# A change to a kernel

A Trainium2 kernel in raw Bass. Each change is traced through the code before it is run; then its result is given, and at the end why.

## The inputs

From the reference program:

~~~python
kernel_name = 'mk_seq_postln_d1_jaxref_r8_f053d9'
~~~

The reference program's inputs, by name, type and shape:

~~~text
L0_attn_q: float32 [4, 512, 128]
L0_attn_Wq: float32 [128, 128]
L0_attn_Wk: float32 [128, 128]
L0_attn_Wv: float32 [128, 128]
L0_attn_Wo: float32 [128, 128]
L0_attn_bo: float32 [128]
L0_ffn_Wqkv: float32 [6, 128, 3072]
L0_ffn_q_scale: float32 [6, 64]
L0_ffn_k_scale: float32 [6, 64]
L0_ffn_Wo: float32 [6, 1024, 128]
L0_ffn_ln_g: float32 [6, 128]
L0_ffn_ln_b: float32 [6, 128]
L0_ffn_W1: float32 [6, 128, 682]
L0_ffn_b1: float32 [6, 682]
L0_ffn_W2: float32 [6, 341, 128]
L0_ffn_b2: float32 [6, 128]
~~~

## The kernel

This version passes the check below. Parts that the changes do not touch are left out, as marked.

~~~python
from contextlib import ExitStack
import math
import numpy as np
import concourse.bass as bass
from concourse import mybir
F32 = mybir.dt.float32
BF16 = mybir.dt.bfloat16
F16 = mybir.dt.float16
U16 = mybir.dt.uint16
ALU = mybir.AluOpType
ACT = mybir.ActivationFunctionType
AX = mybir.AxisListType
P = 128
B, L, C = 4, 512, 128
TPB = L // P
TPL = B * TPB
LN_EPS = 1e-5
XW = L + 8
AH, AD = 16, 8
AROWS = 64 + 36
SLOPE_PARTS = [1 if (h + 1) * 8 % AH == 0 else 2 for h in range(AH)]
STEPS = 4 * 3
DEPTH = 6
TILES = DEPTH * TPL
HEADS, DH = 16, 64
INNER = HEADS * DH
PAIRS = HEADS // 2
WIN = 32
WPT = P // WIN
FF = int(C * 4 * 2 / 3)
FCH = -(-FF // P)
BIAS = 2 * FF + FCH * P
FFN_COLS = BIAS + 2 * FCH + 3
# ... lines 34 to 39 stand in the diff
STEPS_ALL = QUARTERS + 9
def alibi_attention(nc, args, state, first_weights):
    x, eye, wqkvT, woT, bo, q_const, k_const, relu_const, slope_const = args
    x_shift, x1_tok, ident, identb, halfneg, eps = state
    with ExitStack() as ctx:
        def sb(name, shape, dt=F32):
            return ctx.enter_context(nc.sbuf_tensor(name, shape, dt))
        def sem(name):
            return ctx.enter_context(nc.semaphore(name))
        w_sb = sb("a_w", [P, 3 * C])
# ... lines 50 to 53 left out
        qT = sb("a_qT", [AROWS, AH, L], BF16)
        kT = sb("a_kT", [AROWS, AH, L], BF16)
        q_tok = sb("a_q_tok", [P, TPB, AH, 64], BF16)
        k_tok = sb("a_k_tok", [P, TPB, AH, 64], BF16)
        qkv = sb("a_qkv", [P, TPL, 3 * C])
        factor = sb("a_factor", [P, 3])
        scaled = sb("a_scaled", [P, 2, TPB, C])
        rest = sb("a_rest", [P, 2, TPB, C])
        v_ext = sb("a_v_ext", [P, TPB, AH, 32])
        xT = sb("a_xT", [P, 2, TPB, P])
        negmax = sb("a_negmax", [P, TPB, 4])
        m_rest = sb("a_m_rest", [P, TPB, 4])
        m_tok = sb("a_m_tok", [P, TPB, 3, 4], BF16)
        mT = sb("a_mT", [12, L], BF16)
        prob = sb("a_prob", [P, 2, 4, L])
        oT = sb("a_oT", [P, L])
# ... lines 70 to 72 left out
        total = sb("a_total", [P, TPB, P])
        stats = sb("a_stats", [P, TPB, 6])
        mv = sb("a_mv", [P, TPB, 2])
        rstd = sb("a_rstd", [P, TPB])
        x1 = sb("a_x1", [P, TPB, P])
        max_bank = [ctx.enter_context(nc.psum_tensor(f"a_max{i}", [P, L], F32)) for i in range(2)]
# ... lines 79 to 85 stand in the diff
            sem, ["a_turnq_mm", "a_turnk_mm", "a_qT_ok", "a_kT_ok", "a_p1_mm", "a_max_ok", "a_m_ok", "a_m_mm",
                  "a_mT_ok", "a_mrow_ok"])
        sT_mm, exp_ok, o_mm, oT_ok, back_mm, rden_ok, o_ok, oc_mm, oc_ok, y_mm = map(
            sem, ["a_sT_mm", "a_exp_ok", "a_o_mm", "a_oT_ok", "a_back_mm", "a_rden_ok", "a_o_ok", "a_oc_mm", "a_oc_ok",
                  "a_y_mm"])
# ... lines 91 to 116 stand in the diff
            sp.dma_start(kT[64:AROWS].bitcast(U16), k_const).then_inc(loaded, 16)
# ... lines 118 to 186 stand in the diff
                last.then_inc(back_mm, 1)
            def project(b):
                if b:
                    pe.wait_ge(xT_ok, b)
                for t in range(TPB):
                    last = pe.matmul(misc[:, t, :], x1_tok[:, b * TPB + t, :], ident[:], start=True, stop=True,
                                     is_transpose=True)
                last.then_inc(xT_mm, 1)
                pe.wait_ge(xT_ok, b + 1)
                if b:
                    pe.wait_ge(qkv_ok, 2 * b)
# ... lines 198 to 288 stand in the diff
                return act.activation(out, in_, ACT.Copy)
            def turned_x(b):
                act.wait_ge(xT_mm, b + 1)
                if b > 1:
                    act.wait_ge(qkv_mm, b - 1)
                copy(xT[:, b % 2], misc[:]).then_inc(xT_ok, 1)
# ... lines 295 to 334 stand in the diff
            pool.memset(halfneg[:], -0.5)
            pool.memset(eps[:], LN_EPS)
            pool.memset(factor[:, 0:1], float(AD) ** -0.5)
            pool.memset(factor[:, 1:3], 1.0)
# ... lines 339 to 498 stand in the diff
    return to, wqkv[layer][:, at:at + INNER // 2].rearrange("p (q d) -> p q d", d=DH)
def fold_values(nc, wqkv, wo, wv_in, wo_in, loaded, wvo, ident):
    with ExitStack() as ctx:
        wvT = ctx.enter_context(nc.sbuf_tensor("wvT", [P, 2, PAIRS, P], F32))
        turned = ctx.enter_context(nc.psum_tensor("v_turned", [P, PAIRS, P], F32))
        folded = [ctx.enter_context(nc.psum_tensor(f"v_folded{a}", [P, PAIRS, P], F32)) for a in range(2)]
        turn_mm, wvT_ok, fold_mm, even_ok, odd_ok = (
            ctx.enter_context(nc.semaphore(n)) for n in ("v_turn_mm", "wvT_ok", "fold_mm", "wvo_even_ok", "wvo_odd_ok"))
# ... lines 507 to 517 left out
            def turn(l):
                pe.wait_ge(loaded[l % STAGED], 48 * (l // STAGED + 1))
                if l:
                    pe.wait_ge(wvT_ok, l)
                for p in range(PAIRS):
                    last = pe.matmul(turned[:, p, :], wv_in[:, l % STAGED, p * P:(p + 1) * P], ident[:], start=True, stop=True, is_transpose=True)
                last.then_inc(turn_mm, 1)
# ... lines 525 to 538 left out
        def _(act):
            for l in range(DEPTH):
# ... lines 541 to 544 left out
                if l:
                    act.wait_ge(fold_mm, l)
                    act.activation(wvo[:, l - 1, 0:HEADS:2, :], folded[0][:], ACT.Copy).then_inc(even_ok, 1)
            act.wait_ge(fold_mm, DEPTH)
            act.activation(wvo[:, DEPTH - 1, 0:HEADS:2, :], folded[0][:], ACT.Copy).then_inc(even_ok, 1)
        @block.vector
        def _(dve):
            for l in range(DEPTH):
                dve.wait_ge(fold_mm, l + 1)
                dve.tensor_copy(wvo[:, l, 1:HEADS:2, :], folded[1][:]).then_inc(odd_ok, 1)
def projection_block(wqk, wqkv, layer, part, half):
    to = wqk[:, layer % 2, part, half, :].rearrange("p (h d) -> p h d", d=DH // 2)
# ... lines 557 to 565 stand in the diff
        def ps(name, shape):
            return ctx.enter_context(nc.psum_tensor(name, shape, F32))
        def sem(name):
            return ctx.enter_context(nc.semaphore(name))
# ... lines 570 to 578 stand in the diff
        sumk = sb("sumk", [P, L])
        sumq = sb("sumq", [P, L])
        rk = sb("rk", [P, L])
        rq = sb("rq", [P, 2, TPB * GH])
        rq_sum = sb("rq_sum", [P, TPB * GH])
# ... lines 584 to 593 left out
        prob = sb("prob", [P, 2, TPB * GH, 2 * WIN])
# ... lines 595 to 604 left out
        xnT = sb("xnT", [P, L])
        hid = sb("hid", [P, FCH, L])
        bank_a = ps("bank_a", [P, 2, L])
# ... lines 608 to 614 stand in the diff
            sem, ["xk_mm", "xt_mm", "xnT_mm", "gate_mm", "lin_mm", "ff_mm"])
        sqk_ok, sqq_ok, lnk_ok, rk_ok, lnq_ok, rq_ok, exp_ok, z01_ok, z23_ok, xk_ok, xnT_ok, gelu_ok = map(
            sem, ["sqk_ok", "sqq_ok", "lnk_ok", "rk_ok", "lnq_ok", "rq_ok", "exp_ok", "z01_ok", "z23_ok", "xk_ok",
                  "xnT_ok", "gelu_ok"])
        sqk0_ok, sqq0_ok, pk2_ok, pq2_ok = map(sem, ["sqk0_ok", "sqq0_ok", "pk2_ok", "pq2_ok"])
        pk_ok, pq_ok, floor_ok, den_ok, rden_ok, pT_ok, mask_ok, max_ok, floorq_ok, lower_ok = map(
            sem, ["pk_ok", "pq_ok", "floor_ok", "den_ok", "rden_ok", "pT_ok", "mask_ok", "max_ok", "floorq_ok", "lower_ok"])
        xa_ok, xf_ok, bn_ok, mv_ok, xn_ok, hid_ok = map(sem, ["xa_ok", "xf_ok", "bn_ok", "mv_ok", "xn_ok", "hid_ok"])
        sumk_ok, sumq_ok, rotk_ok, kfin_ok, qfin_ok, pn_ok, eps_ok, rstd_ok = map(
            sem, ["sumk_ok", "sumq_ok", "rotk_ok", "kfin_ok", "qfin_ok", "pn_ok", "eps_ok", "rstd_ok"])
        kpad_in, qpair_in, prev_in = sem("kpad_in"), sem("qpair_in"), sem("prev_in")
        def after(eng, s, n, each=1):
# ... lines 627 to 638 left out
        def cols(u, lo=0, hi=P, shift=0):
            at = (u % B) * XW + shift
            return x_shift[lo:hi, at:at + L]
        def tile_cols(u, t):
            at = (u % B) * XW + t * P
            return x_shift[:, at:at + P]
# ... lines 645 to 659 stand in the diff
                        sp.dma_start(*projection_block(wqk_sb, wqkv, layer, part, half)).then_inc(qk_loaded, 16)
            def step(s):
                n = s
                layer, left = divmod(s - 4 * B - LAG_FF - 2, 16)
                if left == 0 and 0 <= layer < DEPTH - 1:
                    after(sp, xf_ok, B * layer + B - 1)
                    sp.dma_start(ffn_sb[:], ffn[layer + 1]).then_inc(ffn_loaded, 16)
                if quarter(n):
                    after(sp, qfin_ok, n)
                    after(sp, s_mm, n - 1)
                    for p in range(2):
                        for half in range(2):
                            sp.dma_start(qpair[64 * half:64 * half + 64, p, :],
                                         qfin[64 * p:64 * p + 64, half, :]).then_inc(qpair_in, 16)
                    after(sp, kfin_ok, n)
                    for hh in range(GH):
                        p, e = hh // 2, hh % 2
                        for half in range(2):
                            to = 64 * half + 32 * e
                            sp.dma_start(kpad[to:to + 32, p, e, WIN:WIN + L],
                                         kfin[32 * hh:32 * hh + 32, half, :]).then_inc(kpad_in, 16)
                u = rows_at(s)
                if u is not None:
                    after(sp, xk_ok, u)
                    after(sp, z_mm, 4 * (u - 2) + 3)
                    sp.dma_start(xk_prev[WIN:P, u % 2], xk_own[0:P - WIN, u % 2]).then_inc(prev_in, 16)
                    sp.dma_start(xk_prev[0:WIN, u % 2, 1:TPB], xk_own[P - WIN:P, u % 2, 0:TPB - 1]).then_inc(prev_in, 16)
                layer, left = divmod(s, 16)
                if left == 2 and layer + 1 < DEPTH:
                    after(sp, q_mm, 16 * layer - 1)
                    load_projection(layer + 1)
# ... lines 691 to 713 left out
            def project_out(n):
                u, g = divmod(n, GROUPS)
                for hh in range(GH):
                    last = pe.matmul(bank_y[:].rearrange("p (t w q) -> p t w q", w=WPT, q=WIN),
                                     wvo[:, layer_of(u), GH * g + hh, :],
                                     zT[:, n % 2, :, :, hh, :].rearrange("p w t q -> p t w q"),
                                     start=(g == 0 and hh == 0), stop=(g == GROUPS - 1 and hh == GH - 1),
                                     skip_group_check=True)
                last.then_inc(y_mm, 1)
            def scores(n):
                for t in range(TPB):
                    for p in range(2):
                        for w in range(WPT):
                            at = t * P + w * WIN
                            c = (t % 2) * 2 * P + p * P
                            last = pe.matmul(bank_z[WIN * w:WIN * w + WIN, t // 2, c:c + P],
                                             qpair[:, p, at:at + WIN],
                                             kpad[:, p, :, at:at + 2 * WIN], start=True, stop=True,
                                             skip_group_check=True)
                last.then_inc(s_mm, 1)
# ... lines 734 to 737 left out
            def turn(out, tiles, mm):
                for t in range(TPB):
                    last = pe.matmul(out[:, t * P:(t + 1) * P], tiles(t), ident[:], start=True, stop=True,
                                     is_transpose=True)
                last.then_inc(mm, 1)
# ... lines 743 to 825 left out
            def copy(out, in_):
                return act.activation(out, in_, ACT.Copy)
# ... lines 828 to 1048 left out
        def sb(name, shape, dt=F32):
            return ctx.enter_context(nc.sbuf_tensor(name, shape, dt))
        def sem(name):
            return ctx.enter_context(nc.semaphore(name))
        feat = sb("feat", [P, TPB, P])
        total = sb("total", [P, TPB, P])
# ... lines 1055 to 1058 left out
        turned = ctx.enter_context(nc.psum_tensor("f_turned", [P, TPB, P], F32))
        feat_ok, turn_mm, sum_ok, bn_ok, mv_ok, eps_ok, rstd_ok, y_ok, stored = map(
            sem, ["feat_ok", "turn_mm", "sum_ok", "f_bn_ok", "f_mv_ok", "f_eps_ok", "f_rstd_ok", "f_y_ok", "stored"])
# ... lines 1062 to 1118 left out
    half = np.arange(0, DH, 2, dtype=np.float32)
# ... lines 1120 to 1127 left out
    rows = np.stack([cos * scale, sin * scale, cos * inv, sin * inv]).astype(np.float32)
# ... lines 1129 to 1132 left out
    ok = (j >= i) & (j <= i + WIN)
# ... lines 1134 to 1139 left out
        part = (a.astype(np.float32).view(np.uint32) & np.uint32(0xFFFF0000)).view(np.float32)
# ... lines 1141 to 1155 left out
        for part in three_parts(slope * inside):
# ... lines 1157 to 1160 left out
        for part in three_parts(np.broadcast_to(slope, (AH, L))):
# ... lines 1162 to 1168 left out
    high = value.astype(np.float16)
# ... lines 1170 to 1172 left out
def attention_then_local_layers(nc, A, out):
    with ExitStack() as ctx:
        def sb(name, shape, dt=F32):
            return ctx.enter_context(nc.sbuf_tensor(name, shape, dt))
        ident = sb("ident", [P, P])
        identb = sb("identb", [P, P], BF16)
        halfneg = sb("halfneg", [P, HEADS])
        eps = sb("eps", [P, TPB])
        wqk_sb = sb("wqk_sb", [P, 2, 2, 2, INNER // 2])
        ffn_sb = sb("ffn_sb", [P, FFN_COLS])
# ... lines 1183 to 1185 left out
        qk_loaded, ffn_loaded = (ctx.enter_context(nc.semaphore(n)) for n in ("qk_loaded", "ffn_loaded"))
        vo_loaded = [ctx.enter_context(nc.semaphore(f"vo{k}_loaded")) for k in range(STAGED)]
        first_weights = []
        for k in range(STAGED):
            first_weights += [(*value_half(wv_in, k, A["wqkv"], k, a), vo_loaded[k]) for a in range(2)]
            first_weights += [(wo_in[:, k], A["wo"][k], vo_loaded[k])]
        for part in range(2):
# ... lines 1193 to 1198 stand in the diff
                             A["relu_const"], A["slope_const"]), (x_shift, x1_tok, ident, identb, halfneg, eps),
                        first_weights)
# ... lines 1201 to 1208 stand in the diff
        return np.concatenate([a[:, DH // 2:], a[:, :DH // 2]], -1)
    a = {"x": i["L0_attn_q"]}
    a["a_wqkv"] = np.concatenate([i[n].T for n in ("L0_attn_Wq", "L0_attn_Wk", "L0_attn_Wv")], 1)
    a["a_wo"] = i["L0_attn_Wo"].T
    a["a_bo"] = i["L0_attn_bo"].reshape(1, C)
    wqkv = i["L0_ffn_Wqkv"]
# ... lines 1215 to 1222 left out
    columns = [i[n][:, :, None] for n in ("L0_ffn_b2", "L0_ffn_ln_g", "L0_ffn_ln_b")]
# ... lines 1224 to 1236 left out
    A = {n[3:]: nc.dram_tensor(n, v.shape, mybir.dt.from_np(v.dtype), kind="ExternalInput").ap()
         for n, v in arrays.items()}
# ... lines 1239 to 1242 left out
~~~

## The check

Each version is built for the chip and then run in the instruction-level simulator with its race detector on. The run must end, and the outputs must be finite and agree with the reference within bounds. A version can fail by a data race, a semaphore race, a deadlock, NaN or inf, wrong values, a read of memory that it has not written, or a refusal by the build. The simulator fills memory that was never written with NaN and refuses most reads of bytes that still belong to an earlier tile.

## Change 1, to the kernel above

~~~diff
--- before.py
+++ after.py
@@ -34,6 +34,7 @@
 STAGED = 3
 GH = 4
 GROUPS = HEADS // GH
+AG = B * 4
 UNITS = DEPTH * B
 QUARTERS = UNITS * GROUPS
 LAG_FF = 7
@@ -79,7 +80,8 @@
         sT_bank = ctx.enter_context(nc.psum_tensor("a_sT", [P, 4, L], F32))
         o_bank = ctx.enter_context(nc.psum_tensor("a_o", [P, L], F32))
         misc = ctx.enter_context(nc.psum_tensor("a_misc", [P, TPB, P], F32))
-        loaded, boot, k_zero, step_ok = sem("a_loaded"), sem("a_boot"), sem("a_k_zero"), sem("a_step_ok")
+        rows_in, loaded = sem("a_rows_in"), sem("a_loaded")
+        boot, k_zero, step_ok = sem("a_boot"), sem("a_k_zero"), sem("a_step_ok")
         xT_mm, xT_ok, qkv_mm, qkv_ok, v_ok, split_ok, cut_ok, chain = map(
             sem, ["a_xT_mm", "a_xT_ok", "a_qkv_mm", "a_qkv_ok", "a_v_ok", "a_split_ok", "a_cut_ok", "a_chain"])
         turnq_mm, turnk_mm, qT_ok, kT_ok, p1_mm, max_ok, m_ok, m_mm, mT_ok, mrow_ok = map(
@@ -91,26 +93,17 @@
         sum_ok, res_ok, bn_ok, mv_ok, eps_ok, rstd_ok, x1_ok, x1T_mm, xw_ok = map(
             sem, ["a_sum_ok", "a_res_ok", "a_bn_ok", "a_mv_ok", "a_eps_ok", "a_rstd_ok", "a_x1_ok", "a_x1T_mm",
                   "a_xw_ok"])
-        def upto(eng, s, b, per_batch, count):
-            n = b * per_batch + count
-            if isinstance(n, int) and n <= 0:
-                return
-            eng.wait_ge(s, n)
-        def run(batch, eng, tail):
-            batch(0, False, True)
-            with eng.Fori(1, B - 1) as b:
-                batch(b, True, True)
-            batch(B - 1, True, False)
-            if tail is not None:
-                tail(B - 1)
+        def upto(eng, s, n):
+            if n > 0:
+                eng.wait_ge(s, n)
         def rows(b):
-            return x1_tok[:, bass.ds(b * TPB, TPB), :]
+            return x1_tok[:, b * TPB:(b + 1) * TPB, :]
         block = ctx.enter_context(nc.Block())
         @block.sync
         def _(sp):
-            sp.dma_start(ident[:], eye).then_inc(loaded, 16)
-            sp.dma_start(x1_tok[:], x.rearrange("b (t p) c -> p (b t) c", p=P)).then_inc(loaded, 16)
-            sp.dma_start(w_sb[:], wqkvT).then_inc(loaded, 16)
+            sp.dma_start(ident[:], eye).then_inc(rows_in, 16)
+            sp.dma_start(x1_tok[:], x.rearrange("b (t p) c -> p (b t) c", p=P)).then_inc(rows_in, 16)
+            sp.dma_start(w_sb[:], wqkvT).then_inc(rows_in, 16)
             sp.dma_start(wo_sb[:], woT).then_inc(loaded, 16)
             sp.dma_start(bo_sb[:], bo.broadcast_to([P, C])).then_inc(loaded, 16)
             sp.dma_start(qT[64:AROWS].bitcast(U16), q_const).then_inc(loaded, 16)
@@ -118,69 +111,84 @@
             sp.dma_start(relu_sb[:].bitcast(U16), relu_const).then_inc(loaded, 16)
             sp.dma_start(slope_sb[:].bitcast(U16), slope_const).then_inc(loaded, 16)
             for to, weights, arrived in first_weights:
-                sp.dma_start(to, weights).then_inc(arrived, 16)
-            def batch(b, behind, ahead):
-                for g in range(4):
-                    upto(sp, mT_ok, b, 4, g + 1)
-                    for piece in range(3):
-                        sp.dma_start(qT[48 + piece:49 + piece, 4 * g:4 * g + 4, :], mT[4 * piece:4 * piece + 4, :]
-                                     ).then_inc(mrow_ok, 16)
-            run(batch, sp, None)
-            sp.wait_ge(mrow_ok, B * 4 * 3 * 16)
+                sp.dma_start(to, weights, allow_slow_non_contiguous=True).then_inc(arrived, 16)
+            for G in range(AG):
+                g = G % 4
+                upto(sp, mT_ok, G + 1)
+                for piece in range(3):
+                    sp.dma_start(qT[48 + piece:49 + piece, 4 * g:4 * g + 4, :], mT[4 * piece:4 * piece + 4, :]
+                                 ).then_inc(mrow_ok, 16)
+            sp.wait_ge(mrow_ok, AG * 3 * 16)
         @block.tensor
         def _(pe):
-            def first_pass(b, g, units):
+            def first_pass(G, units):
+                upto(pe, qT_ok, turned[0])
+                upto(pe, kT_ok, turned[0])
                 for unit in units:
-                    i, h, u = unit // 4, 4 * g + unit % 4, 16 * g + unit
-                    upto(pe, max_ok, b, 64, u - 1)
+                    i, h, u = unit // 4, 4 * (G % 4) + unit % 4, 16 * G + unit
+                    upto(pe, max_ok, u - 1)
                     out = max_bank[u % 2]
                     pe.matmul(out[:], qT[:, h, i * P:(i + 1) * P], kT[:, h, :], start=True, stop=True)
                     for piece in range(SLOPE_PARTS[h]):
                         last = pe.matmul(out[:, i * P:(i + 1) * P], relu_sb[:, 0, :], slope_sb[:, h, piece, :],
                                          start=False, stop=True, skip_group_check=True)
                     last.then_inc(p1_mm, 1)
-            def turn_maxima(b, g):
-                upto(pe, m_ok, b, 4, g + 1)
-                if g == 0:
-                    upto(pe, sum_ok, b, 1, 0)
-                elif g == 1:
-                    upto(pe, mT_ok, b, 4, 1)
-                    upto(pe, xw_ok, b, 1, 0)
-                else:
-                    upto(pe, o_ok, b, 4, g - 1)
+                    issued[0] = u + 1
+            def turn(G):
+                if G % 4 == 0:
+                    upto(pe, split_ok, 2 if G == 0 else 4 + 2 * (G // 4))
+                if G == 1:
+                    upto(pe, split_ok, 4)
+                upto(pe, max_ok, issued[0])
+                for tok, bank, mm, ok in ((q_tok, max_bank[0], turnq_mm, qT_ok), (k_tok, max_bank[1], turnk_mm, kT_ok)):
+                    upto(pe, ok, G)
+                    for k in range(2):
+                        p = 2 * (G % 4) + k
+                        for t in range(TPB):
+                            last = pe.matmul(bank[:].bitcast(BF16)[:, (4 * k + t) * P:(4 * k + t + 1) * P],
+                                             tok[:, t, 2 * p:2 * p + 2, :].rearrange("p h n -> p (h n)"), identb[:],
+                                             start=True, stop=True, is_transpose=True)
+                    last.then_inc(mm, 1)
+                turned[0] = G + 1
+            def turn_maxima(G):
+                b = G // 4
+                upto(pe, m_ok, G + 1)
+                upto(pe, o_ok, G - 1)
+                if G % 4 == 1:
+                    upto(pe, sum_ok, b)
+                if G % 4 == 2:
+                    upto(pe, xw_ok, b)
                 for t in range(TPB):
                     last = pe.matmul(misc[0:12, 0:2, :].bitcast(BF16).rearrange("p a n -> p (a n)")[
                         :, t * P:(t + 1) * P],
                         m_tok[:, t].rearrange("p a h -> p (a h)"), identb[:], start=True, stop=True,
                         is_transpose=True)
                 last.then_inc(m_mm, 1)
-            def scores(b, g, j, half):
+            def scores(G, j, half):
                 if j == 0 and half == 0:
-                    pe.wait_ge(mrow_ok, (b * 4 + g + 1) * 48)
-                u = 8 * g + 2 * j + half
-                upto(pe, exp_ok, b, 32, u - 1)
+                    pe.wait_ge(mrow_ok, (G + 1) * 48)
+                upto(pe, exp_ok, 8 * G + 2 * j + half - 1)
                 for n in range(2):
-                    h = 4 * g + 2 * half + n
+                    h = 4 * (G % 4) + 2 * half + n
                     out = sT_bank[:, 2 * half + n, :]
                     pe.matmul(out, kT[:, h, j * P:(j + 1) * P], qT[:, h, :], start=True, stop=True)
                     for piece in range(SLOPE_PARTS[h]):
                         last = pe.matmul(out[:, j * P:(j + 1) * P], relu_sb[:, 1, :], slope_sb[:, h, piece, :],
                                          start=False, stop=True, skip_group_check=True)
                 last.then_inc(sT_mm, 1)
-            def weigh(b, g, j):
-                upto(pe, exp_ok, b, 32, 8 * g + 2 * j + 2)
+            def weigh(G, j):
+                upto(pe, exp_ok, 8 * G + 2 * j + 2)
                 if j == 0:
-                    upto(pe, oT_ok, b, 4, g)
+                    upto(pe, oT_ok, G)
+                    upto(pe, v_ok, G // 4 + 1)
                 for n in range(4):
-                    last = pe.matmul(o_bank[32 * n:32 * n + 32, :], v_ext[:, j, 4 * g + n, :],
+                    last = pe.matmul(o_bank[32 * n:32 * n + 32, :], v_ext[:, j, 4 * (G % 4) + n, :],
                                      prob[:, j % 2, n, :], start=(j == 0), stop=(j == TPB - 1),
                                      skip_group_check=True)
                 last.then_inc(o_mm, 1)
-            def turn_back(b, g):
-                upto(pe, oT_ok, b, 4, g + 1)
-                upto(pe, mT_ok, b, 4, g + 2 if g < 3 else 4)
-                if g == 3:
-                    upto(pe, o_ok, b, 4, 3)
+            def turn_back(G):
+                upto(pe, oT_ok, G + 1)
+                upto(pe, mT_ok, min(G + 2, AG))
                 for t in range(TPB):
                     last = pe.matmul(misc[:, t, :], oT[:, t * P:(t + 1) * P], ident[:], start=True, stop=True,
                                      is_transpose=True)
@@ -198,91 +206,70 @@
                 for t in range(TPB):
                     last = pe.matmul(sT_bank[:, t, 0:3 * C], xT[:, b % 2, t, :], w_sb[:], start=True, stop=True)
                 last.then_inc(qkv_mm, 1)
-            def turn(b, n):
-                if n == 0:
-                    upto(pe, split_ok, b, 2, 2)
-                    upto(pe, max_ok, b, 64, 0)
-                for tok, bank, mm, ok in ((q_tok, max_bank[0], turnq_mm, qT_ok), (k_tok, max_bank[1], turnk_mm, kT_ok)):
-                    upto(pe, ok, b, 4, n)
-                    for k in range(2):
-                        p = 2 * n + k
-                        for t in range(TPB):
-                            last = pe.matmul(bank[:].bitcast(BF16)[:, (4 * k + t) * P:(4 * k + t + 1) * P],
-                                             tok[:, t, 2 * p:2 * p + 2, :].rearrange("p h n -> p (h n)"), identb[:],
-                                             start=True, stop=True, is_transpose=True)
-                    last.then_inc(mm, 1)
             def turn_outputs(b):
-                upto(pe, o_ok, b, 4, 4)
+                upto(pe, o_ok, 4 * b + 4)
                 for t in range(TPB):
                     last = pe.matmul(misc[:, t, :], o_tok[:, t].rearrange("p h d -> p (h d)"), ident[:],
                                      start=True, stop=True, is_transpose=True)
                 last.then_inc(oc_mm, 1)
             def project_out(b):
-                upto(pe, oc_ok, b, 1, 1)
+                upto(pe, oc_ok, b + 1)
                 for t in range(TPB):
                     last = pe.matmul(misc[:, t, :], ocT[:, t, :], wo_sb[:], start=True, stop=True)
                 last.then_inc(y_mm, 1)
             def turn_x1(b):
-                upto(pe, x1_ok, b, 1, 1)
-                upto(pe, sum_ok, b, 1, 1)
+                upto(pe, x1_ok, b + 1)
+                upto(pe, sum_ok, b + 1)
+                upto(pe, o_ok, min(4 * b + 5, AG))
                 for t in range(TPB):
                     last = pe.matmul(misc[:, t, :], x1[:, t, :], ident[:], start=True, stop=True, is_transpose=True)
                 last.then_inc(x1T_mm, 1)
-            def tail(b):
-                turn_back(b, 3)
-                turn_outputs(b)
-                project_out(b)
-                turn_x1(b)
-            def batch(b, behind, ahead):
-                if not behind:
-                    pe.wait_ge(qkv_ok, 2 * B)
-                    for n in range(4):
-                        turn(b, n)
-                upto(pe, qT_ok, b, 4, 4)
-                upto(pe, kT_ok, b, 4, 4)
-                first_pass(b, 0, range(4))
-                if behind:
-                    turn_back(b - 1, 3)
-                first_pass(b, 0, range(4, 8))
-                if behind:
-                    turn_outputs(b - 1)
-                first_pass(b, 0, range(8, 12))
-                if behind:
-                    project_out(b - 1)
-                first_pass(b, 0, range(12, 16))
-                turn_maxima(b, 0)
-                first_pass(b, 1, range(4))
-                for half in range(2):
-                    scores(b, 0, 0, half)
-                if behind:
-                    upto(pe, mT_ok, b, 4, 1)
-                    turn_x1(b - 1)
-                for g in range(4):
-                    for j in range(3):
-                        for half in range(2):
-                            if g < 3:
-                                first_pass(b, g + 1, range(4 * j + 4 + 2 * half, 4 * j + 6 + 2 * half))
-                            scores(b, g, j + 1, half)
-                        if g == 3 and ahead:
-                            turn(b + 1, j)
-                        weigh(b, g, j)
-                        if j == 0 and g:
-                            turn_back(b, g - 1)
-                    if g < 3:
-                        turn_maxima(b, g + 1)
-                    if g < 2:
-                        first_pass(b, g + 2, range(4))
-                    if g == 3 and ahead:
-                        turn(b + 1, 3)
-                    weigh(b, g, 3)
-                    if g < 3:
-                        for half in range(2):
-                            scores(b, g + 1, 0, half)
-            pe.wait_ge(loaded, 16 * 9)
+            def group(G):
+                b, g = divmod(G, 4)
+                for j in range(3):
+                    for half in range(2):
+                        if G + 1 < AG:
+                            first_pass(G + 1, range(4 * j + 4 + 2 * half, 4 * j + 6 + 2 * half))
+                        if j == 1 and half == 1 and G + 2 < AG:
+                            turn(G + 2)
+                        scores(G, j + 1, half)
+                    weigh(G, j)
+                    if j == 0 and G:
+                        turn_back(G - 1)
+                    if j == 1 and g == 0 and b:
+                        turn_outputs(b - 1)
+                    if j == 1 and g == 1 and b:
+                        turn_x1(b - 1)
+                    if j == 2 and g == 0 and b:
+                        project_out(b - 1)
+                if G + 1 < AG:
+                    turn_maxima(G + 1)
+                if G + 2 < AG:
+                    first_pass(G + 2, range(4))
+                weigh(G, 3)
+                if G + 1 < AG:
+                    for half in range(2):
+                        scores(G + 1, 0, half)
+            issued, turned = [0], [0]
+            pe.wait_ge(rows_in, 16 * 3)
             pe.wait_ge(boot, 4)
             for b in range(B):
                 project(b)
-            run(batch, pe, tail)
+            pe.wait_ge(loaded, 16 * 6)
+            pe.wait_ge(qkv_ok, 2 * B)
+            turn(0)
+            first_pass(0, range(16))
+            turn_maxima(0)
+            turn(1)
+            first_pass(1, range(4))
+            for half in range(2):
+                scores(0, 0, half)
+            for G in range(AG):
+                group(G)
+            turn_back(AG - 1)
+            turn_outputs(B - 1)
+            project_out(B - 1)
+            turn_x1(B - 1)
         @block.scalar
         def _(act):
             def copy(out, in_):
@@ -295,40 +282,44 @@
             def projections(b):
                 act.wait_ge(qkv_mm, b + 1)
                 copy(qkv[:, b * TPB:b * TPB + 2, :], sT_bank[:, 0:2, 0:3 * C]).then_inc(qkv_ok, 1)
-            def tail(b):
-                upto(act, oc_mm, b, 1, 1)
-                upto(act, y_mm, b, 1, 0)
+            def turned_outputs(b):
+                upto(act, oc_mm, b + 1)
+                upto(act, y_mm, b)
                 copy(ocT[:], misc[:]).then_inc(oc_ok, 1)
-            def batch(b, behind, ahead):
-                if behind:
-                    tail(b - 1)
-                upto(act, o_mm, b, 16, 0)
-                copy(v_ext[:, :, :, 0:AD], qkv[:, bass.ds(b * TPB, TPB), 2 * C:3 * C].rearrange(
+            def values(b):
+                upto(act, o_mm, 16 * b)
+                copy(v_ext[:, :, :, 0:AD], qkv[:, b * TPB:(b + 1) * TPB, 2 * C:3 * C].rearrange(
                     "p t (h d) -> p t h d", d=AD)).then_inc(v_ok, 1)
-                upto(act, m_mm, b, 4, 1)
-                copy(mT[:], turned_maxima).then_inc(mT_ok, 1)
-                for g in range(4):
-                    for j in range(TPB):
-                        for half in range(2):
-                            u = 8 * g + 2 * j + half
-                            upto(act, sT_mm, b, 32, u + 1)
-                            upto(act, o_mm, b, 16, 4 * g + j - 1)
-                            act.activation(prob[:, j % 2, 2 * half:2 * half + 2, :],
-                                           sT_bank[:, 2 * half:2 * half + 2, :], ACT.Exp).then_inc(exp_ok, 1)
-                    if g < 3:
-                        upto(act, m_mm, b, 4, g + 2)
-                        copy(mT[:], turned_maxima).then_inc(mT_ok, 1)
-                    upto(act, o_mm, b, 16, 4 * g + 4)
-                    upto(act, back_mm, b, 4, g)
-                    copy(oT[:], o_bank[:]).then_inc(oT_ok, 1)
-            turned_maxima = misc[0:12, 0:2, :].bitcast(BF16).rearrange("p a n -> p (a n)")
-            act.wait_ge(loaded, 16 * 9)
+            def maxima_rows(G):
+                upto(act, m_mm, G + 1)
+                copy(mT[:], misc[0:12, 0:2, :].bitcast(BF16).rearrange("p a n -> p (a n)")).then_inc(mT_ok, 1)
+            def group(G):
+                b, g = divmod(G, 4)
+                for j in range(TPB):
+                    for half in range(2):
+                        upto(act, sT_mm, 8 * G + 2 * j + half + 1)
+                        upto(act, o_mm, 4 * G + j - 1)
+                        act.activation(prob[:, j % 2, 2 * half:2 * half + 2, :],
+                                       sT_bank[:, 2 * half:2 * half + 2, :], ACT.Exp).then_inc(exp_ok, 1)
+                    if j == 0 and g == 0 and b:
+                        values(b)
+                    if j == 2 and g == 0 and b:
+                        turned_outputs(b - 1)
+                if G + 1 < AG:
+                    maxima_rows(G + 1)
+                upto(act, o_mm, 4 * G + 4)
+                upto(act, back_mm, G)
+                copy(oT[:], o_bank[:]).then_inc(oT_ok, 1)
             act.wait_ge(boot, 4)
             for b in range(B):
                 turned_x(b)
                 projections(b)
             act.wait_ge(qkv_ok, 2 * B)
-            run(batch, act, tail)
+            values(0)
+            maxima_rows(0)
+            for G in range(AG):
+                group(G)
+            turned_outputs(B - 1)
         @block.gpsimd
         def _(pool):
             pool.memset(x_shift[:], 0.0)
@@ -339,160 +330,174 @@
             pool.memset(v_ext[:].rearrange("p t h n -> p (t h n)"), 0.0).then_inc(chain, 1)
             pool.wait_ge(chain, 1)
             pool.memset(v_ext[:, :, :, AD:AD + 1], 1.0).then_inc(boot, 1)
-            def times(out, in_, n):
-                ones = factor[:, n:n + 1].unsqueeze(2).unsqueeze(3).broadcast_to([P, TPB, AH, AD])
-                return pool.tensor_tensor(out, in_, ones, ALU.mult)
-            def split(b, part, tok, slots):
+            cuts = [0]
+            def cut(instruction):
+                instruction.then_inc(cut_ok, 1)
+                cuts[0] += 1
+                return cuts[0]
+            def split(b, part, tok, slots, lo, hi):
                 def heads(ap):
-                    return ap.rearrange("p t (h d) -> p t h d", d=AD)
+                    return ap.rearrange("p t (h d) -> p t h d", d=AD)[:, :, lo:hi, :]
                 def place(n):
-                    return tok[:, :, :, n * AD:(n + 1) * AD]
+                    return tok[:, :, lo:hi, n * AD:(n + 1) * AD]
+                def times(out, in_, n):
+                    ones = factor[:, n:n + 1].unsqueeze(2).unsqueeze(3).broadcast_to([P, TPB, hi - lo, AD])
+                    return pool.tensor_tensor(out, in_, ones, ALU.mult)
                 high, mid, low = slots
                 whole, left = heads(scaled[:, part]), heads(rest[:, part])
-                times(whole, heads(qkv[:, bass.ds(b * TPB, TPB), part * C:(part + 1) * C]), part).then_inc(cut_ok, 1)
-                upto(pool, cut_ok, b, 8, 4 * part + 1)
-                times(place(high[0]), whole, 2).then_inc(cut_ok, 1)
-                upto(pool, cut_ok, b, 8, 4 * part + 2)
-                pool.tensor_tensor(left, whole, place(high[0]), ALU.subtract).then_inc(cut_ok, 1)
-                upto(pool, cut_ok, b, 8, 4 * part + 3)
-                times(place(mid[0]), left, 2).then_inc(cut_ok, 1)
+                done = cut(times(whole, heads(qkv[:, b * TPB:(b + 1) * TPB, part * C:(part + 1) * C]), part))
+                upto(pool, cut_ok, done)
+                done = cut(times(place(high[0]), whole, 2))
+                upto(pool, cut_ok, done)
+                done = cut(pool.tensor_tensor(left, whole, place(high[0]), ALU.subtract))
+                upto(pool, cut_ok, done)
+                done = cut(times(place(mid[0]), left, 2))
                 for again in high[1:]:
                     times(place(again), whole, 2)
                 for again in mid[1:]:
                     times(place(again), left, 2)
-                upto(pool, cut_ok, b, 8, 4 * part + 4)
+                upto(pool, cut_ok, done)
                 pool.tensor_tensor(place(low[0]), left, place(mid[0]), ALU.subtract).then_inc(split_ok, 1)
-            def tail(b):
-                upto(pool, mv_ok, b, 1, 1)
-                upto(pool, x1_ok, b, 1, 0)
+            def split_heads(b, lo, hi):
+                upto(pool, turnk_mm, 4 * b)
+                split(b, 0, q_tok, ((0, 1, 4), (2, 3), (5,)), lo, hi)
+                split(b, 1, k_tok, ((0, 2, 5), (1, 3), (4,)), lo, hi)
+            def inverse_deviation(b):
+                upto(pool, mv_ok, b + 1)
+                upto(pool, x1_ok, b)
                 pool.tensor_tensor(rstd[:], mv[:, :, 1], eps[:, 0:TPB], ALU.add).then_inc(eps_ok, 1)
-                upto(pool, eps_ok, b, 1, 1)
+                upto(pool, eps_ok, b + 1)
                 pool.tensor_tensor(rstd[:], rstd[:], halfneg[:, 0:TPB], ALU.pow).then_inc(rstd_ok, 1)
-            def batch(b, behind, ahead):
-                upto(pool, qkv_ok, b, 0 if behind else 2, 2 * B if behind else 2)
-                upto(pool, turnk_mm, b, 4, 0)
-                split(b, 0, q_tok, ((0, 1, 4), (2, 3), (5,)))
-                split(b, 1, k_tok, ((0, 2, 5), (1, 3), (4,)))
-                if behind:
-                    tail(b - 1)
             pool.wait_ge(boot, 4)
-            run(batch, pool, tail)
+            pool.wait_ge(qkv_ok, 2)
+            split_heads(0, 0, 4)
+            split_heads(0, 4, AH)
+            pool.wait_ge(qkv_ok, 2 * B)
+            split_heads(1, 0, AH)
+            for b in range(B):
+                inverse_deviation(b)
+                if b + 2 < B:
+                    split_heads(b + 2, 0, AH)
         @block.vector
         def _(dve):
-            def maxima(b, g, units):
+            steps = [0]
+            def step(instruction):
+                instruction.then_inc(step_ok, 1)
+                steps[0] += 1
+                return steps[0]
+            def maxima(G, units):
                 for unit in units:
-                    u = 16 * g + unit
-                    upto(dve, p1_mm, b, 64, u + 1)
+                    u = 16 * G + unit
+                    upto(dve, p1_mm, u + 1)
                     if unit == 0:
-                        upto(dve, m_ok, b, 4, g)
+                        upto(dve, m_ok, G)
                     dve.tensor_reduce(negmax[:, unit // 4, unit % 4:unit % 4 + 1], max_bank[u % 2][:], AX.X, ALU.max,
                                       negate=True).then_inc(max_ok, 1)
-            def split_maxima(b, g):
-                upto(dve, max_ok, b, 64, 16 * g + 16)
-                upto(dve, m_mm, b, 4, g)
-                n = 3 * g
-                dve.tensor_copy(m_tok[:, :, 0, :], negmax[:]).then_inc(step_ok, 1)
-                upto(dve, step_ok, b, STEPS, n + 1)
-                dve.tensor_tensor(m_rest[:], negmax[:], m_tok[:, :, 0, :], ALU.subtract).then_inc(step_ok, 1)
-                upto(dve, step_ok, b, STEPS, n + 2)
-                dve.tensor_copy(m_tok[:, :, 1, :], m_rest[:]).then_inc(step_ok, 1)
-                upto(dve, step_ok, b, STEPS, n + 3)
+            def split_maxima(G):
+                upto(dve, max_ok, 16 * G + 16)
+                upto(dve, m_mm, G)
+                upto(dve, step_ok, step(dve.tensor_copy(m_tok[:, :, 0, :], negmax[:])))
+                upto(dve, step_ok, step(dve.tensor_tensor(m_rest[:], negmax[:], m_tok[:, :, 0, :], ALU.subtract)))
+                upto(dve, step_ok, step(dve.tensor_copy(m_tok[:, :, 1, :], m_rest[:])))
                 dve.tensor_tensor(m_tok[:, :, 2, :], m_rest[:], m_tok[:, :, 1, :], ALU.subtract).then_inc(m_ok, 1)
-            def divide(b, g):
-                upto(dve, back_mm, b, 4, g + 1)
-                upto(dve, o_ok, b, 4, g)
+            def divide(G):
+                g = G % 4
+                upto(dve, back_mm, G + 1)
+                upto(dve, o_ok, G)
                 src = misc[:].rearrange("p t (h n) -> p t h n", n=32)
                 dve.reciprocal(rden[:], src[:, :, :, AD]).then_inc(rden_ok, 1)
-                upto(dve, rden_ok, b, 4, g + 1)
+                upto(dve, rden_ok, G + 1)
                 if g == 0:
-                    upto(dve, oc_mm, b, 1, 0)
+                    upto(dve, oc_mm, G // 4)
                 dve.tensor_tensor(o_tok[:, :, 4 * g:4 * g + 4, :], src[:, :, :, 0:AD],
                                   rden[:].unsqueeze(3).broadcast_to([P, TPB, 4, AD]), ALU.mult).then_inc(o_ok, 1)
             def projections(b):
                 dve.wait_ge(qkv_mm, b + 1)
                 dve.tensor_copy(qkv[:, b * TPB + 2:(b + 1) * TPB, :], sT_bank[:, 2:4, 0:3 * C]).then_inc(qkv_ok, 1)
-            def turned(b, n):
+            def turned(G):
+                n = G % 4
                 for turned_to, bank, mm, ok in ((qT, max_bank[0], turnq_mm, qT_ok), (kT, max_bank[1], turnk_mm, kT_ok)):
-                    upto(dve, mm, b, 4, n + 1)
+                    upto(dve, mm, G + 1)
                     for a in range(2):
                         src = bank[64 * a:64 * a + 64, :].bitcast(BF16).rearrange("p (k l) -> p k l", k=2)
                         last = dve.tensor_copy(turned_to[0:64, 4 * n + a:4 * n + a + 3:2, :], src)
                     last.then_inc(ok, 1)
+            def add_rows(b):
+                upto(dve, y_mm, b + 1)
+                upto(dve, x1_ok, b)
+                dve.tensor_tensor(total[:], misc[:], rows(b), ALU.add).then_inc(sum_ok, 1)
             def statistics(b):
-                upto(dve, y_mm, b, 1, 1)
-                dve.tensor_tensor(total[:], misc[:], rows(b), ALU.add).then_inc(sum_ok, 1)
-                upto(dve, sum_ok, b, 1, 1)
+                upto(dve, sum_ok, b + 1)
                 dve.tensor_tensor(total[:], total[:], bo_sb[:].unsqueeze(1).broadcast_to([P, TPB, C]),
                                   ALU.add).then_inc(res_ok, 1)
-                upto(dve, res_ok, b, 1, 1)
-                upto(dve, rstd_ok, b, 1, 0)
+                upto(dve, res_ok, b + 1)
+                upto(dve, rstd_ok, b)
                 for t in range(TPB):
                     last = dve.bn_stats(stats[:, t, :], total[:, t, :])
                 last.then_inc(bn_ok, 1)
-                dve.wait_ge(boot, 4)
-                upto(dve, bn_ok, b, 1, 1)
+                upto(dve, bn_ok, b + 1)
                 for t in range(TPB):
                     last = dve.bn_aggr(mv[:, t, :], stats[:, t, :])
                 last.then_inc(mv_ok, 1)
             def normalize(b):
-                upto(dve, rstd_ok, b, 1, 1)
-                upto(dve, x1T_mm, b, 1, 0)
+                upto(dve, rstd_ok, b + 1)
+                upto(dve, x1T_mm, b)
                 for t in range(TPB):
                     last = dve.tensor_scalar(x1[:, t, :], total[:, t, :], mv[:, t, 0:1], rstd[:, t:t + 1],
                                              ALU.subtract, ALU.mult)
                 last.then_inc(x1_ok, 1)
-                upto(dve, x1_ok, b, 1, 1)
+                upto(dve, x1_ok, b + 1)
                 dve.tensor_scalar(rows(b), x1[:], 1.0, None, ALU.mult)
             def shifted(b):
-                upto(dve, x1T_mm, b, 1, 1)
+                upto(dve, x1T_mm, b + 1)
                 flat = misc[:].rearrange("p t n -> p (t n)")
-                dve.tensor_copy(x_shift[0:64, bass.ds(b * XW, L)], flat[0:64])
-                dve.tensor_copy(x_shift[64:P, bass.ds(b * XW + 1, L)], flat[64:P]).then_inc(xw_ok, 1)
+                dve.tensor_copy(x_shift[0:64, b * XW:b * XW + L], flat[0:64])
+                dve.tensor_copy(x_shift[64:P, b * XW + 1:b * XW + 1 + L], flat[64:P]).then_inc(xw_ok, 1)
+            def group(G):
+                b, g = divmod(G, 4)
+                for j in range(3):
+                    if G + 1 < AG:
+                        maxima(G + 1, range(4 * j + 4, 4 * j + 8))
+                    if j == 0 and G:
+                        divide(G - 1)
+                    if j == 0 and g == 1 and b:
+                        normalize(b - 1)
+                    if j == 1 and G + 2 < AG:
+                        turned(G + 2)
+                    if j == 2 and g == 1 and b:
+                        shifted(b - 1)
+                    if j == 2 and g == 0 and b:
+                        add_rows(b - 1)
+                if G + 1 < AG:
+                    split_maxima(G + 1)
+                if g == 0 and b:
+                    statistics(b - 1)
+                if G + 2 < AG:
+                    maxima(G + 2, range(4))
             def tail(b):
-                divide(b, 3)
+                divide(4 * b + 3)
+                add_rows(b)
                 statistics(b)
                 normalize(b)
                 shifted(b)
-            def batch(b, behind, ahead):
-                if not behind:
-                    for n in range(4):
-                        turned(b, n)
-                maxima(b, 0, range(4))
-                if behind:
-                    divide(b - 1, 3)
-                maxima(b, 0, range(4, 12))
-                if behind:
-                    statistics(b - 1)
-                maxima(b, 0, range(12, 16))
-                split_maxima(b, 0)
-                if behind:
-                    normalize(b - 1)
-                maxima(b, 1, range(4))
-                if behind:
-                    shifted(b - 1)
-                for g in range(4):
-                    for j in range(3):
-                        if g < 3:
-                            maxima(b, g + 1, range(4 * j + 4, 4 * j + 8))
-                        if g == 3 and ahead:
-                            turned(b + 1, j)
-                        if j == 0 and g:
-                            divide(b, g - 1)
-                    if g < 3:
-                        split_maxima(b, g + 1)
-                    if g < 2:
-                        maxima(b, g + 2, range(4))
-                    if g == 3 and ahead:
-                        turned(b + 1, 3)
             dve.memset(q_tok[:].rearrange("p t h n -> p (t h n)"), 0.0).then_inc(boot, 1)
             dve.memset(k_tok[:].rearrange("p t h n -> p (t h n)"), 0.0).then_inc(k_zero, 1)
             dve.wait_ge(k_zero, 1)
             dve.memset(k_tok[:, :, :, 48:51], 1.0).then_inc(boot, 1)
-            dve.wait_ge(loaded, 16 * 9)
+            dve.wait_ge(rows_in, 16 * 3)
             dve.tensor_copy(identb[:], ident[:]).then_inc(boot, 1)
             for b in range(B):
                 projections(b)
-            run(batch, dve, tail)
+            dve.wait_ge(loaded, 16 * 6)
+            dve.wait_ge(boot, 4)
+            turned(0)
+            maxima(0, range(16))
+            split_maxima(0)
+            turned(1)
+            maxima(1, range(4))
+            for G in range(AG):
+                group(G)
+            tail(B - 1)
 def value_half(wv_in, k, wqkv, layer, a):
     to = wv_in[:, k].rearrange("p (q a d) -> p a q d", a=2, d=DH)[:, a]
     at = 2 * INNER + a * (INNER // 2)
@@ -557,9 +562,9 @@
     columns = wqkv[layer][:, part * INNER:(part + 1) * INNER].rearrange("p (h g d) -> p g h d", g=2, d=DH // 2)
     return to, columns[:, half]
 def local_layers(nc, args, state, held):
-    (wqkv, ffn, qk_scales, rot_base, masks) = args
+    wqkv, ffn = args
     x_shift, ident, halfneg, eps = state
-    (wqk_sb, wvo, ffn_sb), (qk_loaded, ffn_loaded) = held
+    (wqk_sb, wvo, ffn_sb, scale_sb, rot_sb, mask_sb), (qk_loaded, ffn_loaded, const_in) = held
     with ExitStack() as ctx:
         def sb(name, shape, dt=F32):
             return ctx.enter_context(nc.sbuf_tensor(name, shape, dt))
@@ -570,9 +575,6 @@
         w1_sb, w2_sb = ffn_sb[:, 0:2 * FF], ffn_sb[:, 2 * FF:2 * FF + FCH * P]
         b_lin, b_gate = (ffn_sb[:, BIAS + FCH * k:BIAS + FCH * (k + 1)] for k in range(2))
         b2_sb, ln_g, ln_b = (ffn_sb[:, BIAS + 2 * FCH + k:BIAS + 2 * FCH + k + 1] for k in range(3))
-        scale_sb = sb("scale_sb", [P, 4, DEPTH])
-        rot_sb = sb("rot_sb", [P, 4, L])
-        mask_sb = sb("mask_sb", [P, 8, 2 * WIN])
         same_head = sb("same_head", [P, P])
         pick_head = sb("pick_head", [P, GH])
         sq = sb("sq", [P, 2, L])
@@ -608,7 +610,7 @@
         bank_z = ps("bank_z", [P, WPT, L])
         bank_y = ps("bank_y", [P, L])
         bank_f = ps("bank_f", [P, L])
-        const_in, const_ok, prev_zero, kpad_zero = map(sem, ["const_in", "const_ok", "prev_zero", "kpad_zero"])
+        const_ok, prev_zero, kpad_zero = map(sem, ["const_ok", "prev_zero", "kpad_zero"])
         k_mm, q_mm, sumk_mm, sumq_mm, s_mm, z_mm, y_mm = map(
             sem, ["k_mm", "q_mm", "sumk_mm", "sumq_mm", "s_mm", "z_mm", "y_mm"])
         xk_mm, xt_mm, xnT_mm, gate_mm, lin_mm, ff_mm = map(
@@ -645,15 +647,6 @@
         block = ctx.enter_context(nc.Block())
         @block.sync
         def _(sp):
-            for hh in range(GH):
-                for part in range(2):
-                    for half in range(2):
-                        at = 2 * part * DH + half * (DH // 2)
-                        sp.dma_start(scale_sb[32 * hh:32 * hh + 32, 2 * part + half, :],
-                                     qk_scales.rearrange("a (l n) -> (a n) l", l=DEPTH)[at:at + DH // 2], allow_slow_non_contiguous=True
-                                     ).then_inc(const_in, 16)
-            sp.dma_start(rot_sb[:], rot_base).then_inc(const_in, 16)
-            sp.dma_start(mask_sb[:], masks).then_inc(const_in, 16)
             def load_projection(layer):
                 for part in range(2):
                     for half in range(2):
@@ -1193,6 +1186,16 @@
             for half in range(2):
                 first_weights += [(*projection_block(wqk_sb, A["wqkv"], 0, part, half), qk_loaded)]
         first_weights += [(ffn_sb[:], A["ffn"][0], ffn_loaded)]
+        scale_sb = sb("scale_sb", [P, 4, DEPTH])
+        rot_sb = sb("rot_sb", [P, 4, L])
+        mask_sb = sb("mask_sb", [P, 8, 2 * WIN])
+        const_in = ctx.enter_context(nc.semaphore("const_in"))
+        for hh in range(GH):
+            for row in range(4):
+                columns = A["scales"].rearrange("a (l n) -> (a n) l", l=DEPTH)
+                at = 2 * (row // 2) * DH + (row % 2) * (DH // 2)
+                first_weights += [(scale_sb[32 * hh:32 * hh + 32, row, :], columns[at:at + DH // 2], const_in)]
+        first_weights += [(rot_sb[:], A["rot"], const_in), (mask_sb[:], A["masks"], const_in)]
         x_shift = sb("x_shift", [P, B * XW])
         x1_tok = sb("x1_tok", [P, TPL, P])
         alibi_attention(nc, (A["x"], A["eye"], A["a_wqkv"], A["a_wo"], A["a_bo"], A["q_const"], A["k_const"],
@@ -1201,8 +1204,9 @@
         wvo = sb("wvo", [P, DEPTH, HEADS, P])
         fold_values(nc, A["wqkv"], A["wo"], wv_in, wo_in, vo_loaded, wvo, ident)
         staging.close()
-        local_layers(nc, (A["wqkv"], A["ffn"], A["scales"], A["rot"], A["masks"]),
-                     (x_shift, ident, halfneg, eps), ((wqk_sb, wvo, ffn_sb), (qk_loaded, ffn_loaded)))
+        local_layers(nc, (A["wqkv"], A["ffn"]),
+                     (x_shift, ident, halfneg, eps), ((wqk_sb, wvo, ffn_sb, scale_sb, rot_sb, mask_sb),
+                                                      (qk_loaded, ffn_loaded, const_in)))
         last_norm(nc, out, x_shift, x1_tok, ident, halfneg, eps)
 def laid_out(i):
     def swapped(a):
~~~

### Trace

1. Hunks in the diff's order.
- `AG = B * 4` = 16 global groups.
- `a_loaded` splits into `rows_in` (3 DMAs) and `loaded` (6).
- `upto`/`run` lose the Fori loop and its batch scaling; `rows` becomes static.
- SP: same mT to qT DMAs, indexed by G.
- PE: `first_pass`, `turn`, `turn_maxima`, `scores`, `weigh`, `turn_back` and `turn_x1` take global counts. `turn` moves two groups ahead. The misc bank gets a new order of users.
- ACT: `values`, `maxima_rows`, `group`.
- Pool: `split` takes head ranges, `cuts` counts, `split_heads` interleaves with `inverse_deviation`.
- DVE: `step`, `maxima`, `divide`, `turned`, `add_rows`, `statistics`, `group`, `tail`.
- The constants `scale_sb`, `rot_sb`, `mask_sb` and `const_in` move to the outer function and load through `first_weights`.

2. Load counts. `rows_in` receives ident, x1_tok, w_sb = 48, and PE and DVE wait for 48. `loaded` receives wo, bo, q_const, k_const, relu, slope = 96, and both wait for 96 before the first use of qT rows 64 and up. `const_in` was 4·2·2 + 2 = 18 DMAs and is now 4·4 + 2 = 18; rows `2*part+half` match `row`, with `at` = 0, 32, 128, 160 as before. The waits on it are left out, but their total is unchanged.

3. Space. The constants add 4·6·4 = 96 B, 8192 B and 2048 B per partition during attention. Sizes estimated from printed and likely hidden buffers give about 200 KiB against roughly 208. The total cannot be formed exactly because several declarations are left out, so no fault is claimed.

4. Can PE read q_tok before Pool has split it? Pool's `split_ok` reaches 2 (batch 0, heads 0-3), 4 (the rest), 6, 8, 10. `turn(0)` waits 2, `turn(1)` waits 4, `turn(4)` waits 6, `turn(8)` 8, `turn(12)` 10. In reverse, `split_heads(b)` waits `turnk_mm` ≥ 4b, so batch b-1 has been turned. Heads 4-15 written during `turn(0)` are disjoint from the heads it reads.

5. Pool deadlock? `split_heads(2)` stands after `inverse_deviation(0)`, which needs `mv_ok` 1 from DVE `group(4)`. Its split is needed by `turn(8)` in `group(6)`. `split_heads(3)` needs `mv_ok` 2 from `group(8)` and is used in `group(10)`. Both come in time.

6. max_bank sharing. In `group(0)`, after units 10, 11 of G=1, `issued` = 28. `turn(2)` waits `max_ok` 28, and DVE has done `maxima(1, range(8, 12))` just before `turned(2)`. The next `first_pass` waits `qT_ok` and `kT_ok` ≥ 3. In `group(13)`, `turn(15)` follows the same pattern with 16·14+12 = 236. Closed by the `turned[0]` waits.

7. qT rows 48-50. `turned(G+2)` rewrites heads last used by group G-2. PE had waited `mrow_ok` for that group and issued its scores before the turn; matmuls complete in program order, and DVE waits `turnq_mm`. For mT, `maxima_rows(G+1)` follows `turn_maxima(G+1)`, issued after scores of G waited `(G + 1) * 48`. Ordered.

8. v_ext: `values(b)` waits `o_mm` 16b; `weigh(4b, 0)` waits `v_ok` b+1. ACT does `values` after only the two j=0 exponentials, which PE's scores feed earlier. No cycle.

9. misc, middle trip b=1.
- `group(4)`: `turn_back(3)` waits `mT_ok` 5, `turn_outputs(0)` waits `o_ok` 4, `project_out(0)` waits `oc_ok` 1, `turn_maxima(5)` waits `sum_ok` 1.
- `group(5)`: `turn_back(4)` waits `mT_ok` 6, `turn_x1(0)` waits `o_ok` 5, `turn_maxima(6)` waits `xw_ok` 1.

Each reader is waited for before the next overwrite. DVE runs `maxima` before `add_rows`, so PE's passes are not blocked by it.

10. In ordinary groups `divide(G-2)` reads misc, and the guard before the next `turn_back(G-1)` is indirect: `turn_maxima(G)` has `upto(pe, o_ok, G - 1)`. What happens where no `turn_maxima` lies between two `turn_back` calls? `group(15)` skips it because `G + 1 < AG` is false. PE issues `turn_back(14)` at j=0 of `group(15)`, then after the group `turn_back(15)`, both into `misc[:, t, :]`.

11. The waits of `turn_back(15)` are `oT_ok` ≥ 16 and `mT_ok` ≥ min(17, 16) = 16. The removed code had `if g == 3: upto(pe, o_ok, b, 4, 3)`, which is `o_ok` ≥ 15 here. The reader is `divide(14)` in DVE `group(15)`: after `back_mm` 15 it does the reciprocal from misc and the multiply from misc, then raises `o_ok` to 15.

12. Is `o_ok` 15 implied some other way?
- `mT_ok` 16 comes from `maxima_rows(15)`, after `turn_maxima(15)`, which waited `m_ok` 16 and `o_ok` 14. DVE's `split_maxima(15)` is in `group(14)`, before `divide(14)`.
- `oT_ok` 16 comes from ACT after `o_mm` 64 and `back_mm` 15; those are PE increments, and ACT waits on nothing from DVE in `group(15)`.
- PE in `group(15)` runs only `scores` and `weigh`, waiting on `exp_ok`, `oT_ok` 15 and `v_ok` 4. `first_pass`, `turn` and `turn_maxima` are all skipped.

No path leads from `divide(14)` to `turn_back(15)`. DVE may still be reading misc while PE writes the same bytes of the same bank. The Trainium skill's PSUM page says TensorE writing and VectorE reading one bank and quadrant together is a collision and must be guarded by a semaphore.

13. Remaining tail: `turn_outputs(3)` waits `o_ok` 16, `project_out(3)` `oc_ok` 4, `turn_x1(3)` `x1_ok` 4, `sum_ok` 4 and `o_ok` 16. Those are closed. Only step 12 stays open.

14. Weighing. Counts, splits and middle groups close, and no cycle was found. Values would probably be right in time order, since `divide(14)` is short beside the remaining exponentials of `group(15)`, but the access pair has no ordering edge. The forecast is that the race detector reports a write of `a_misc` by `turn_back(15)` against the read in `divide(14)`. The main doubt is whether the detector flags a pair that lies far apart in simulated time.

Verdict before the run: it fails with a data race (chance of passing: 13 in 100).

### Result

The version failed with a data race.

~~~text
PsumBankConflict: PSUM bank conflict (core 0): PE WRITE(a_misc) and the earlier DVE READ(a_misc) both use PSUM bank 7, partitions 0-31, and nothing orders them: the earlier instruction is DVE instruction #473 and engine PE is only synchronized with DVE instructions through #471.
Prior Instruction I-4607 : DVE TensorTensor wait:S[a_rden_ok]>=15 out=[dt.float32@a_o_tok_set+64:[[512, 128], [128, 4], [1, 32]]] in=[dt.float32@a_misc_set:[[512, 128], [32, 16], [1, 8]], dt.float32@a_rden_set:[[16, 128], [1, 16], [0, 8]]] op=AluOpType.mult  update:S[a_o_ok]++1
Current Instruction I-2994 :  PE Matmult wait:S[a_mT_ok]>=16 out=[dt.float32@a_misc_set:[[512, 128], [1, 128]]] in=[dt.float32@ident_set:[[128, 128], [1, 128]], dt.float32@a_oT_set:[[512, 128], [1, 128]]] start_tensor_calc=True stop_tensor_calc=True is_transpose=True tile_size=(128, 128) tile_position=(0, 0) 
~~~

## Trying a fix

Step 12 found it. DVE #473 is the multiply of `divide(14)`, which raises `a_o_ok` to 15; the PE Matmult waiting `a_mT_ok` >= 16 is the first of `turn_back(15)`, synchronized with DVE only through #471. The last call needs `o_ok` 15; elsewhere `turn_maxima` supplies it.

~~~diff
--- before.py
+++ after.py
@@ -190,4 +190,6 @@
                 upto(pe, oT_ok, G + 1)
                 upto(pe, mT_ok, min(G + 2, AG))
+                if G == AG - 1:
+                    upto(pe, o_ok, G)
                 for t in range(TPB):
                     last = pe.matmul(misc[:, t, :], oT[:, t * P:(t + 1) * P], ident[:], start=True, stop=True,
~~~

Before `turn_back(15)` writes misc, PE now waits for `o_ok` 15, which `divide(14)` raises after both of its reads. DVE reaches it in `group(15)` after `back_mm` 15, already issued by PE, so no cycle arises. Earlier calls keep their waits: `turn_maxima` of the preceding group covers `o_ok` G-1 and the `mT_ok` wait covers ACT. The remaining risk is a second fault in left-out lines or in the tail that this race hid. Chance of passing: 77 in 100.

The patched version passed the check.

The run confirms that a wait of PE for `o_ok` 15 before `turn_back(15)` closes the conflict, and that no fault hidden behind it fails the check; the patched version was not run on a chip. The patch cures the fault. The guard `if G == AG - 1:` confines the wait to the one call that lacked it, so no other call gains order and no part of the change is given up.

## Why change 1 failed

The rule is the Trainium skill's, from its PSUM page: a TensorE write and a VectorE read in one bank and quadrant at once raise an error and can return wrong data, so a semaphore has to order them. Before the change, `if g == 3:` with `upto(pe, o_ok, b, 4, 3)` gave that order, and the change deleted it. A chip has the same missing order and would be harmed if the write of `turn_back(15)` began before the reads of `divide(14)` had ended; how often that would happen was not measured.

The trace in hindsight. The trace's forecast was right, and by the real cause; steps 10 to 12 decided it. Recounted, the counts hold: 48, 96, 18 DMAs, 28, 236, `o_ok` 14 against 15. One statement is false: step 12 says that PE in `group(15)` "runs only `scores` and `weigh`", but PE also issues `turn_back(14)` there at j=0, as step 10 says. Its waits, `oT_ok` 15 and `mT_ok` 16, do not depend on `divide(14)`, so the conclusion stands. Step 3's "about 200 KiB" was an estimate over left-out declarations; the version built and ran to the conflict, so space is settled. The result also settles step 14's doubt: the checker does flag a pair that no wait orders. The pass of the patched version bears out step 13, that the remaining tail is closed.

To carry over. When a batch-specific wait is replaced by one implied through another call, as `turn_maxima` implied `o_ok` here, trace the final group, where that call is skipped, and check that each overwrite of a shared buffer is still ordered after its last reader, by its own wait or through others.
